# A change to a kernel

A Trainium2 kernel in Tile for eight cores. Each change is traced through the code before it is run; then its result is given, and at the end why.

## The inputs

From the reference program:

~~~python
kernel_name = 'mk_seq_preln_d1_jaxref_r8_f2696e'
_drawn_inputs = setup_float32
def setup_float32(seed: int=0):
    np.random.seed(seed)
    _w = jnp.asarray
    def _L0_attn_setup():
        import jax, jax.numpy as jnp
        import numpy as np
        NUM_HEADS = 16
        HIDDEN = 128
        HEAD = HIDDEN // NUM_HEADS
        key = jax.random.key(0)
        k1, k2 = jax.random.split(key)
        embeddings = jax.random.normal(k1, (4, 256, HIDDEN), dtype=jnp.float32)
        w_qkv = jax.random.normal(k2, (HIDDEN, 3 * HIDDEN), dtype=jnp.float32) * (1.0 / np.sqrt(HIDDEN))
        return {'embeddings': embeddings, 'w_qkv': w_qkv}
    _L0_attn_in = _L0_attn_setup()
    def _L0_ffn_setup():
        import jax, jax.numpy as jnp
        import numpy as np
        EPS = 1e-09
        key = jax.random.key(0)
        k1, k2, k3, k4 = jax.random.split(key, 4)
        B, T, H, D, E = (2, 256, 128, 128, 8)
        x = jax.random.normal(k1, (B, T, H), dtype=jnp.float32)
        gate_w = jax.random.normal(k2, (E, H), dtype=jnp.float32) * 0.02
        gate_up_proj = jax.random.normal(k3, (E, H, 2 * D), dtype=jnp.float32) * 0.02
        down_proj = jax.random.normal(k4, (E, D, H), dtype=jnp.float32) * 0.02
        return {'x': x, 'gate_w': gate_w, 'gate_up_proj': gate_up_proj, 'down_proj': down_proj}
    _L0_ffn_in = _L0_ffn_setup()
    _d = {'L0_attn_embeddings': _L0_attn_in['embeddings'], 'L0_attn_w_qkv': _L0_attn_in['w_qkv'], 'L0_ffn_gate_w': _L0_ffn_in['gate_w'], 'L0_ffn_gate_up_proj': _L0_ffn_in['gate_up_proj'], 'L0_ffn_down_proj': _L0_ffn_in['down_proj']}
    _x0 = _d['L0_attn_embeddings']
    _d['L0_attn_embeddings'] = jax.random.normal(jax.random.fold_in(jax.random.key(0), 1), (16, 512, 128), dtype=_x0.dtype)
    del _x0
    return _d
def setup_float32(seed=0):
    import zlib
    import numpy as np
    out = dict(_drawn_inputs(seed))
    spreads = {}
    factors = {'L0_ffn_gate_w': 8.0, 'L0_ffn_gate_up_proj': 8.0, 'L0_ffn_down_proj': 8.0}
    for name, (base, spread) in spreads.items():
        noise = np.random.default_rng([zlib.crc32(name.encode()), seed]).standard_normal(out[name].shape)
        drawn = base * np.exp(spread * noise) if base else spread * noise
        out[name] = jnp.asarray(drawn.astype(out[name].dtype))
    for name, factor in factors.items():
        out[name] = (out[name] * factor).astype(out[name].dtype)
    return out
def setup_inputs():
    return {k: jnp.asarray(v).astype(jnp.bfloat16) for k, v in setup_float32(0).items()}
~~~

## The kernel

This version passes the check below.

~~~python
import math
import concourse.bass as bass
from concourse import mybir
from concourse.masks import make_identity
F32 = mybir.dt.float32
BF16 = mybir.dt.bfloat16
ACT = mybir.ActivationFunctionType
ALU = mybir.AluOpType
AX = mybir.AxisListType
ENG = mybir.EngineType
NCORE = 8
H = 16
D = 8
HID = 128
NE = 8
SCALE = 1.0 / math.sqrt(128.0)
GROUPS = [list(range(8))]
F2MAX = 40.0
EPS = 1e-9
BLOCKS = [(0, 0, 2), (0, 2, 2), (1, 0, 2), (1, 2, 2)]
def input_shard_spec():
    return {"L0_attn_embeddings": (("core_a", "core_b", "hbm"), None, None)}
def kernel(tc, ins, outs):
    nc = tc.nc
    x_d = ins["L0_attn_embeddings"]
    w_d = ins["L0_attn_w_qkv"]
    gw_d = ins["L0_ffn_gate_w"]
    gu_d = ins["L0_ffn_gate_up_proj"]
    dp_d = ins["L0_ffn_down_proj"]
    out_d = outs[0]
    PSUM = bass.MemoryType.PSUM
    DRAM = bass.MemoryType.DRAM
    with (
        tc.tile_pool(name="const", bufs=1) as cp,
        tc.tile_pool(name="work", bufs=2) as wp,
        tc.tile_pool(name="pt", bufs=5) as pp,
        tc.tile_pool(name="dr", bufs=2, space=DRAM) as drp,
        tc.tile_pool(name="ps_s", bufs=2, space=PSUM) as ps_s,
        tc.tile_pool(name="ps_f", bufs=2, space=PSUM) as ps_f,
        tc.tile_pool(name="ps_o", bufs=1, space=PSUM) as ps_o,
        tc.tile_pool(name="ps_m", bufs=1, space=PSUM) as ps_m,
    ):
        x_sb = cp.tile([128, 2, 4, HID], BF16, name="x_sb")
        xr = x_d.rearrange("b (p t) h -> p b t h", t=4)
        nc.sync.dma_start(out=x_sb[:, 0], in_=xr[:, 0])
        w_sb = cp.tile([128, 384], BF16, name="w_sb")
        nc.scalar.dma_start(out=w_sb[:], in_=w_d[:, :])
        nc.sync.dma_start(out=x_sb[:, 1], in_=xr[:, 1])
        gw_sb = cp.tile([NE, HID], BF16, name="gw_sb")
        nc.sync.dma_start(out=gw_sb[:], in_=gw_d[:, :])
        gu_sb = cp.tile([128, NE, 256], BF16, name="gu_sb")
        nc.sync.dma_start(out=gu_sb[:], in_=gu_d.rearrange("e h q -> h e q"))
        dp_sb = cp.tile([128, NE, HID], BF16, name="dp_sb")
        nc.sync.dma_start(out=dp_sb[:], in_=dp_d.rearrange("e q h -> q e h"))
        warm = cp.tile([128, 512], BF16, name="warm")
        epsb = cp.tile([128, 1], F32, name="epsb")
        epsq = cp.tile([128, 1], F32, name="epsq")
        thr = cp.tile([1, 1], F32, name="thr")
        nhalf = cp.tile([128, 8], F32, name="nhalf")
        vaug = cp.tile([128, 2, 4, H, 9], BF16, name="vaug")
        vsafe = cp.tile([128, 2, 4, H, 9], BF16, name="vsafe")
        idb = cp.tile([128, 128], BF16, name="idb")
        idf = cp.tile([128, 128], F32, name="idf")
        mask = cp.tile([128, H], F32, name="mask")
        bd = cp.tile([128, H, D], F32, name="bd")
        xres = cp.tile([128, 2, 4, HID], F32, name="xres")
        nc.vector.memset(warm[:], 0.0)
        nc.vector.memset(epsb[:], 1e-5)
        nc.vector.memset(thr[:], -F2MAX)
        nc.vector.memset(nhalf[:], -0.5)
        nc.vector.memset(vaug[:, :, :, :, 8:9], 1.0)
        def head_select(t, pat):
            nc.gpsimd.memset(t, 1.0)
            nc.gpsimd.affine_select(
                out=t, in_=t, compare_op=ALU.is_ge, fill=0.0, base=0,
                pattern=[[-8, H]] + pat, channel_multiplier=1,
            )
            nc.gpsimd.affine_select(
                out=t, in_=t, compare_op=ALU.is_ge, fill=0.0, base=7,
                pattern=[[8, H]] + pat, channel_multiplier=-1,
            )
        head_select(mask[:], [])
        head_select(bd[:], [[0, D]])
        make_identity(nc, idb[:])
        nc.gpsimd.tensor_copy(xres[:, 0], x_sb[:, 0])
        nc.gpsimd.tensor_copy(xres[:, 1], x_sb[:, 1])
        kT = [cp.tile([128, 512], BF16, name=f"kT{b}") for b in range(2)]
        qT = [cp.tile([128, 512], BF16, name=f"qT{b}") for b in range(2)]
        qm = [[cp.tile([128, 512], BF16, name=f"qm{b}_{h}") for h in range(H)] for b in range(2)]
        xnT = [cp.tile([128, 512], BF16, name=f"xnT{b}") for b in range(2)]
        gwT = cp.tile([128, NE], F32, name="gwT")
        def warm_pe(n):
            for _ in range(n):
                wps = ps_s.tile([128, 512], F32, name="wps", tag="s")
                nc.tensor.matmul(wps[:], warm[:, 0:128], warm[:], start=True, stop=True)
        def guard_gram():
            gp = ps_f.tile([128, 2, 128], F32, name="gp", tag="f")
            for i in range(2):
                wi = w_sb[:, i * 128 : (i + 1) * 128]
                nc.tensor.matmul(gp[:, i], wi, wi, start=True, stop=True)
            g0 = wp.tile([128, 128], F32, name="g0")
            nc.scalar.copy(g0[:], gp[:, 0])
            return gp, g0
        def guard_norms(gp, g0):
            g1 = wp.tile([128, 128], F32, name="g1")
            nc.vector.tensor_tensor(out=g1[:], in0=g0[:], in1=gp[:, 1], op=ALU.mult)
            g2 = wp.tile([128, 128], F32, name="g2")
            gr = wp.tile([128, 1], F32, name="gr")
            nc.vector.scalar_tensor_tensor(
                out=g2[:], in0=g1[:], scalar=1.0, in1=bd[:].rearrange("p h d -> p (h d)"),
                op0=ALU.mult, op1=ALU.mult, accum_out=gr[:],
            )
            fp = ps_f.tile([1, H], F32, name="fp", tag="f")
            nc.tensor.matmul(fp[:], gr[:], mask[:], start=True, stop=True)
            return fp
        def guard_flag(fp):
            scr = wp.tile([1, H], F32, name="scr")
            flag = wp.tile([1, 1], F32, name="flag")
            nc.scalar.activation(scr[:], fp[:], ACT.Relu, bias=thr[:], accum_out=flag[:])
            return flag
        def safe_attention():
            sp = wp
            xnTs = cp.tile([128, 2, 512], BF16, name="xnTs")
            kTs = cp.tile([128, 2, 512], BF16, name="kTs")
            qTs = cp.tile([128, 2, 512], BF16, name="qTs")
            att = cp.tile([128, 2, 4, HID], F32, name="att")
            nc.gpsimd.memset(vsafe[:], 1.0)
            for b in range(2):
                for t in range(4):
                    xt = x_sb[:, b, t, :]
                    junk = sp.tile([128, HID], F32, name="junk")
                    xc = sp.tile([128, HID], F32, name="xc")
                    nm = sp.tile([128, 1], F32, name="nm")
                    var = sp.tile([128, 1], F32, name="var")
                    xn = sp.tile([128, HID], BF16, name="xns")
                    nc.scalar.activation(junk[:], xt, ACT.Copy, scale=-1.0 / HID, accum_out=nm[:])
                    nc.scalar.activation(xc[:], xt, ACT.Identity, bias=nm[:])
                    nc.scalar.activation(
                        junk[:], xc[:], ACT.Square, scale=1.0 / math.sqrt(HID), accum_out=var[:]
                    )
                    nc.gpsimd.tensor_scalar(var[:], var[:], 1e-5, None, op0=ALU.add)
                    nc.gpsimd.tensor_tensor(out=var[:], in0=var[:], in1=nhalf[:, 0:1], op=ALU.pow)
                    nc.gpsimd.tensor_scalar(xn[:], xc[:], var[:, 0:1], None, op0=ALU.mult)
                    tp = ps_m.tile([128, 128], BF16, name="tps", tag="m")
                    nc.tensor.transpose(tp[:], xn[:], idb[:])
                    nc.scalar.copy(xnTs[:, b, t * 128 : (t + 1) * 128], tp[:])
                for dst, c0 in ((qTs, 0), (kTs, 128)):
                    pr = ps_f.tile([128, 512], F32, name="prs", tag="f")
                    nc.tensor.matmul(
                        pr[:], w_sb[:, c0 : c0 + 128], xnTs[:, b, :], start=True, stop=True
                    )
                    nc.scalar.copy(dst[:, b, :], pr[:])
                vp = ps_f.tile([128, 4, H, D], F32, name="vps", tag="f")
                for t in range(4):
                    nc.tensor.matmul(
                        vp[:, t], xnTs[:, b, t * 128 : (t + 1) * 128], w_sb[:, 256:384],
                        start=True, stop=True,
                    )
                nc.scalar.copy(vsafe[:, b, :, :, 0:8], vp[:])
            with tc.For_i(0, H, 1) as h:
                for b in range(2):
                    qh = sp.tile([128, 512], BF16, name="qhs")
                    mh = sp.tile([128, 1], F32, name="mhs")
                    vh = sp.tile([128, 4, 9], BF16, name="vhs")
                    oh = sp.tile([128, 4, D], F32, name="ohs")
                    nc.gpsimd.tensor_copy(mh[:], mask[:, bass.ds(h, 1)])
                    nc.gpsimd.tensor_copy(vh[:], vsafe[:, b, :, bass.ds(h, 1), :])
                    nc.gpsimd.tensor_scalar(qh[:], qTs[:, b, :], mh[:, 0:1], None, op0=ALU.mult)
                    for t in range(4):
                        s_ps = ps_f.tile([128, 512], F32, name="sps", tag="f")
                        nc.tensor.matmul(
                            s_ps[:], qh[:, t * 128 : (t + 1) * 128], kTs[:, b, :],
                            start=True, stop=True,
                        )
                        sc = sp.tile([128, 512], F32, name="scs")
                        nc.scalar.mul(sc[:], s_ps[:], SCALE)
                        ng = sp.tile([128, 1], F32, name="ngs")
                        nc.vector.tensor_reduce(out=ng[:], in_=sc[:], op=ALU.max, axis=AX.X)
                        nc.vector.tensor_scalar(ng[:], ng[:], -1.0, None, op0=ALU.mult)
                        p = sp.tile([128, 512], BF16, name="pss")
                        nc.scalar.activation(p[:], sc[:], ACT.Exp, bias=ng[:])
                        tp = ps_m.tile([128, 512], BF16, name="tps", tag="m")
                        for kc in range(4):
                            ks = slice(kc * 128, (kc + 1) * 128)
                            nc.tensor.transpose(tp[:, ks], p[:, ks], idb[:])
                        pT = sp.tile([128, 512], BF16, name="pTs")
                        nc.scalar.copy(pT[:], tp[:])
                        op = ps_o.tile([128, 9], F32, name="ops", tag="o")
                        for kc in range(4):
                            nc.tensor.matmul(
                                op[:], pT[:, kc * 128 : (kc + 1) * 128], vh[:, kc, :],
                                start=(kc == 0), stop=(kc == 3),
                            )
                        dr = sp.tile([128, 1], F32, name="drs")
                        nc.vector.reciprocal(dr[:], op[:, 8:9])
                        nc.vector.tensor_scalar(
                            oh[:, t, :], op[:, 0:8], dr[:, 0:1], None, op0=ALU.mult
                        )
                    nc.gpsimd.tensor_copy(
                        att[:, b].rearrange("p t (h d) -> p t h d", d=D)[:, :, bass.ds(h, 1), :],
                        oh[:].unsqueeze(2),
                    )
            nc.gpsimd.tensor_tensor(out=xres[:], in0=xres[:], in1=att[:], op=ALU.add)
            nc.gpsimd.memset(w_sb[:], 0.0)
        def ln_stats(src, nt):
            st = wp.tile([128, nt, 6], F32, name=f"st{nt}")
            mv = wp.tile([128, nt, 2], F32, name=f"mv{nt}")
            for t in range(nt):
                nc.vector.bn_stats(st[:, t, :], src[:, t, :])
            for t in range(nt):
                nc.vector.bn_aggr(mv[:, t, :], st[:, t, :])
            return mv
        def ln_rstd_pool(mv, nt):
            rs = wp.tile([128, nt], F32, name=f"rs{nt}")
            nc.gpsimd.tensor_scalar(rs[:], mv[:, :, 1], 1e-5, None, op0=ALU.add)
            nc.gpsimd.tensor_tensor(out=rs[:], in0=rs[:], in1=nhalf[:, :nt], op=ALU.pow)
            return rs
        def ln_rstd_act(mv, nt):
            rs = wp.tile([128, nt], F32, name=f"rs{nt}")
            nc.scalar.activation(rs[:], mv[:, :, 1], ACT.Sqrt, bias=epsb[:])
            nc.vector.reciprocal(rs[:], rs[:])
            return rs
        def ln_apply(xn, src, mv, rs, t, eng):
            eng.tensor_scalar(
                xn, src, mv[:, t, 0:1], rs[:, t : t + 1], op0=ALU.subtract, op1=ALU.mult
            )
        class StageA:
            def __init__(self, b):
                self.b = b
            def stats(self):
                self.mv = ln_stats(x_sb[:, self.b], 4)
            def rstd(self):
                self.rs = (ln_rstd_act if self.b == 0 else ln_rstd_pool)(self.mv, 4)
            def apply(self):
                self.xn = wp.tile([128, 4, HID], BF16, name="xn")
                for t in (0, 2, 1, 3) if self.b == 0 else range(4):
                    ln_apply(
                        self.xn[:, t, :], x_sb[:, self.b, t, :], self.mv, self.rs, t,
                        nc.gpsimd if self.b == 0 and t >= 2 else nc.vector,
                    )
            def trans(self):
                tp = ps_m.tile([128, 512], BF16, name="tp", tag="m")
                for t in range(4):
                    nc.tensor.transpose(tp[:, t * 128 : (t + 1) * 128], self.xn[:, t, :], idb[:])
                self.tp = tp
            def trans_copy(self):
                nc.vector.tensor_copy(xnT[self.b][:], self.tp[:])
            def qk(self):
                b = self.b
                self.qp = ps_m.tile([128, 512], F32, name="qp", tag="m")
                nc.tensor.matmul(self.qp[:], w_sb[:, 0:128], xnT[b][:], start=True, stop=True)
                self.kp = ps_f.tile([128, 512], F32, name="kp", tag="f")
                nc.tensor.matmul(self.kp[:], w_sb[:, 128:256], xnT[b][:], start=True, stop=True)
            def q_copy(self, sl):
                nc.vector.tensor_copy(qT[self.b][:, sl], self.qp[:, sl])
            def k_copy(self, copy, sl):
                copy(kT[self.b][:, sl], self.kp[:, sl])
            def v(self):
                self.vp = ps_f.tile([128, 4, H, D], F32, name="vp", tag="f")
                for t in range(4):
                    nc.tensor.matmul(
                        self.vp[:, t], xnT[self.b][:, t * 128 : (t + 1) * 128], w_sb[:, 256:384],
                        start=True, stop=True,
                    )
            def v_copy(self):
                nc.vector.tensor_copy(vaug[:, self.b, :, :, 0:8], self.vp[:])
        LO, HI, ALL = slice(0, 256), slice(256, 512), slice(0, 512)
        def make_mask(b, h, eng, sl):
            eng.tensor_scalar(
                qm[b][h][:, sl], qT[b][:, sl], mask[:, h : h + 1], 1.0, op0=ALU.mult, op1=ALU.mult
            )
        def attn_slot(blk, i, o_ps):
            b, t0, nt = BLOCKS[blk]
            q0, nq = t0 * 128, nt * 128
            nh = 2 // nt
            heads = [i * nh + j for j in range(nh)]
            s_ps = ps_s.tile([128, nh, 4, nq], F32, name=f"s_ps{nt}", tag="s")
            for j, h in enumerate(heads):
                for kc in range(4):
                    nc.tensor.matmul(
                        s_ps[:, j, kc], kT[b][:, kc * 128 : (kc + 1) * 128],
                        qm[b][h][:, q0 : q0 + nq], start=True, stop=True,
                    )
            p = pp.tile([128, nh, 4, nq], BF16, name=f"p{nt}", tag="p")
            nc.scalar.activation(p[:], s_ps[:], ACT.Exp, scale=SCALE)
            def pv():
                for j, h in enumerate(heads):
                    for qt in range(nt):
                        for kc in range(4):
                            nc.tensor.matmul(
                                o_ps[:, qt, h, :], p[:, j, kc, qt * 128 : (qt + 1) * 128],
                                vaug[:, b, kc, h, :],
                                start=(h == 0 and qt == 0 and kc == 0), stop=(kc == 3),
                                skip_group_check=True,
                            )
            return pv
        class Post:
            def __init__(self, blk, o_ps, last):
                self.b, self.t0, self.nt = BLOCKS[blk]
                self.o_ps, self.last = o_ps, last
                self.tok = self.nt * 128
                self.ne = 2 // self.nt
                self.gu, self.gs, self.gm, self.tbs = {}, {}, {}, {}
            def norm(self):
                nt, o_ps = self.nt, self.o_ps
                rec = wp.tile([128, nt, H], F32, name=f"rec{nt}")
                nc.vector.reciprocal(rec[:], o_ps[:, :, :, 8])
                ctx = wp.tile([128, nt, H, D], F32, name=f"ctx{nt}")
                nc.vector.tensor_tensor(
                    out=ctx[:], in0=o_ps[:, :, :, 0:8],
                    in1=rec[:].unsqueeze(3).to_broadcast([128, nt, H, D]), op=ALU.mult,
                )
                self.x1 = wp.tile([128, nt, HID], F32, name=f"x1{nt}", bufs=3)
                nc.vector.tensor_tensor(
                    out=self.x1[:], in0=ctx[:].rearrange("p t h d -> p t (h d)"),
                    in1=xres[:, self.b, self.t0 : self.t0 + nt, :], op=ALU.add,
                )
                self.mv = ln_stats(self.x1, nt)
                self.rs = ln_rstd_pool(self.mv, nt)
            def ln2(self):
                nt = self.nt
                self.h2 = h2 = wp.tile([128, nt, HID], F32, name=f"h2{nt}")
                for t in range(nt):
                    ln_apply(h2[:, t, :], self.x1[:, t, :], self.mv, self.rs, t, nc.vector)
            def ln2_t(self, ts):
                nt, h2 = self.nt, self.h2
                if 0 in ts:
                    self.hp = ps_m.tile([128, nt * 128], F32, name=f"hp{nt}", tag="m")
                hp = self.hp
                for t in ts:
                    nc.tensor.transpose(hp[:, t * 128 : (t + 1) * 128], h2[:, t, :], idf[:])
                if nt - 1 in ts:
                    self.h2T32 = wp.tile([128, nt * 128], F32, name=f"h2T32{nt}")
                    nc.vector.tensor_copy(self.h2T32[:], hp[:])
                    self.h2T = wp.tile([128, nt * 128], BF16, name=f"h2T{nt}")
                    nc.vector.tensor_copy(self.h2T[:], self.h2T32[:])
            def logits(self, ts):
                nt = self.nt
                bc = [128, nt, NE]
                if 0 in ts:
                    self.lg = ps_m.tile([128, nt, NE], F32, name=f"lg{nt}", tag="m")
                lg = self.lg
                for t in ts:
                    nc.tensor.matmul(
                        lg[:, t, :], self.h2T32[:, t * 128 : (t + 1) * 128], gwT[:],
                        start=True, stop=True,
                    )
                if nt - 1 not in ts:
                    return
                mx = wp.tile([128, nt], F32, name=f"mx{nt}")
                nc.vector.tensor_reduce(out=mx[:], in_=lg[:], op=ALU.max, axis=AX.X)
                self.sh = wp.tile(bc, F32, name=f"sh{nt}")
                nc.vector.tensor_tensor(
                    out=self.sh[:], in0=lg[:], in1=mx[:].unsqueeze(2).to_broadcast(bc),
                    op=ALU.subtract,
                )
            def rexp(self):
                self.pe = wp.tile([128, self.nt, NE], F32, name=f"pe{self.nt}")
                nc.scalar.activation(self.pe[:], self.sh[:], ACT.Exp)
            def route(self):
                nt, pe = self.nt, self.pe
                bc = [128, nt, NE]
                top = wp.tile([128, nt, 8], F32, name=f"top{nt}")
                for t in range(nt):
                    nc.vector.max(out=top[:, t, :], in_=pe[:, t, :])
                sm = wp.tile([128, nt], F32, name=f"sm{nt}")
                nc.vector.tensor_reduce(out=sm[:], in_=pe[:], op=ALU.add, axis=AX.X)
                e2 = wp.tile([128, nt], F32, name=f"e2{nt}")
                nc.vector.tensor_tensor(
                    out=e2[:], in0=top[:, :, 0], in1=top[:, :, 1], op=ALU.add
                )
                nc.vector.memset(top[:, :, 2:8], -1.0)
                nc.vector.scalar_tensor_tensor(
                    out=sm[:], in0=sm[:], scalar=EPS, in1=e2[:], op0=ALU.mult, op1=ALU.add
                )
                rem = wp.tile(bc, F32, name=f"rem{nt}")
                for t in range(nt):
                    nc.vector.match_replace(
                        out=rem[:, t, :], in_to_replace=top[:, t, :],
                        in_values=pe[:, t, :], imm_value=0.0,
                    )
                nc.vector.scalar_tensor_tensor(
                    out=sm[:], in0=sm[:], scalar=EPS, in1=e2[:], op0=ALU.mult, op1=ALU.add
                )
                sel = wp.tile(bc, F32, name=f"sel{nt}")
                nc.vector.tensor_tensor(out=sel[:], in0=pe[:], in1=rem[:], op=ALU.subtract)
                nc.vector.reciprocal(sm[:], sm[:])
                self.r = wp.tile([128, NE, nt], BF16, name=f"r{nt}")
                nc.vector.scalar_tensor_tensor(
                    out=self.r[:].rearrange("p e t -> p t e"), in0=sel[:], scalar=0.5,
                    in1=sm[:].unsqueeze(2).to_broadcast(bc),
                    op0=ALU.mult, op1=ALU.mult,
                )
                self.c = wp.tile([128, NE, self.tok], BF16, name=f"c{nt}")
            def rbc_dma(self):
                nt = self.nt
                rt = ps_f.tile([NE * nt, 128], BF16, name=f"rt{nt}", tag="f")
                nc.tensor.transpose(rt[:], self.r[:].rearrange("p e t -> p (e t)"), idb[:])
                rts = wp.tile([NE * nt, 128], BF16, name=f"rts{nt}")
                nc.vector.tensor_copy(rts[:], rt[:])
                rd = drp.tile([NE * nt, 128], BF16, name=f"rd{nt}")
                nc.sync.dma_start(out=rd[:], in_=rts[:])
                self.rb = wp.tile([128, NE, self.tok], BF16, name=f"rb{nt}")
                nc.sync.dma_start(
                    out=self.rb[:].rearrange("p e q -> p (e q)"),
                    in_=rd[:].rearrange("a q -> (a q)").unsqueeze(0).to_broadcast([128, NE * self.tok]),
                )
            def rbc_pe(self):
                nt = self.nt
                per = NE // nt
                self.rb = wp.tile([128, NE, self.tok], BF16, name=f"rb{nt}")
                for i in range(nt):
                    es = slice(i * per, (i + 1) * per)
                    rb = ps_s.tile([128, per, self.tok], F32, name=f"rbp{nt}", tag="s")
                    for e in range(per):
                        for t in range(nt):
                            nc.tensor.matmul(
                                rb[:, e, t * 128 : (t + 1) * 128],
                                self.r[:, i * per + e, t : t + 1].to_broadcast([128, 128]), idb[:],
                                start=True, stop=True,
                            )
                    nc.scalar.copy(self.rb[:, es, :], rb[:])
            def gu_mm(self, i, w, gu=None):
                ne, tok = self.ne, self.tok
                if w == 0:
                    if gu is None:
                        gu = ps_f.tile([128, 2, ne, tok], F32, name=f"gu{self.nt}", tag="f")[:]
                    self.gu[i] = gu
                for j in range(ne):
                    nc.tensor.matmul(
                        self.gu[i][:, w, j], gu_sb[:, i * ne + j, w * 128 : (w + 1) * 128],
                        self.h2T[:], start=True, stop=True,
                    )
            def glu_mul(self, i):
                ne, tok, gu = self.ne, self.tok, self.gu[i]
                if i % 2 == 0:
                    self.gs[i // 2] = wp.tile([128, 2, ne, tok], BF16, name="gs", tag="gs", bufs=4)
                    self.gm[i // 2] = wp.tile([128, 2, ne, tok], BF16, name="gm", tag="gm", bufs=4)
                gs, gm = self.gs[i // 2][:, i % 2], self.gm[i // 2][:, i % 2]
                nc.vector.tensor_copy(gs, gu[:, 0])
                nc.vector.tensor_tensor(out=gm, in0=gs, in1=gu[:, 1], op=ALU.mult)
            def glu(self, j):
                ne, tok = self.ne, self.tok
                th = wp.tile([128, 2, ne, tok], BF16, name="th", tag="th", bufs=3)
                nc.scalar.activation(th[:], self.gs[j][:], ACT.Tanh, scale=0.5)
                self.tbs[j] = wp.tile([128, 2, ne, tok], BF16, name="tb", tag="tb", bufs=6)
                nc.vector.scalar_tensor_tensor(
                    out=self.tbs[j][:], in0=th[:], scalar=1.0, in1=self.gm[j][:],
                    op0=ALU.add, op1=ALU.mult,
                )
            def group(self, i, gu=None):
                self.gu_mm(i, 0, gu)
                self.gu_mm(i, 1, gu)
                self.glu_mul(i)
                if i % 2:
                    self.glu(i // 2)
            def scale(self, i, eng):
                n = 2 * self.ne
                sl = slice(i * n, (i + 1) * n)
                eng.tensor_tensor(
                    out=self.c[:, sl, :], in0=self.tbs[i][:].rearrange("p a e q -> p (a e) q"),
                    in1=self.rb[:, sl, :], op=ALU.mult,
                )
            def down(self):
                for t in range(self.nt):
                    self.down_mm(t, 0, NE)
                self.emit()
            def down_part(self, i0, i1):
                for i in range(i0, min(i1, self.nt * NE)):
                    self.down_mm(i // NE, i % NE, i % NE + 1)
            def down_mm(self, t, e0, e1):
                nt = self.nt
                if t == 0 and e0 == 0:
                    pool, tag = (ps_s, "s") if self.last else (ps_m, "m")
                    self.dn = pool.tile([128, nt, HID], F32, name=f"dn{nt}", tag=tag)
                for e in range(e0, e1):
                    nc.tensor.matmul(
                        self.dn[:, t, :], self.c[:, e, t * 128 : (t + 1) * 128], dp_sb[:, e, :],
                        start=(e == 0), stop=(e == NE - 1),
                    )
            def emit(self):
                nt, dn = self.nt, self.dn
                ob = wp.tile([128, nt * HID], BF16, name=f"ob{nt}")
                nc.vector.tensor_tensor(
                    out=ob[:], in0=self.x1[:].rearrange("p t h -> p (t h)"),
                    in1=dn[:].rearrange("p t h -> p (t h)"), op=ALU.add,
                )
                every = wp.tile([128, NCORE, nt * HID], BF16, name=f"every{nt}")
                with tc.collective(replica_groups=GROUPS, shared_outs=[every[:]], sems=1) as cc:
                    (recv,) = cc.sems
                    inc = cc.remote_dma_broadcast_einops(
                        every[:], ob[:], remote_sem=recv, repeat="R p f -> S p R f"
                    )
                    cc.wait_inc(recv, inc, acquire=[every[:]])
                ov = out_d.rearrange("(r b) (p t) h -> b p r t h", b=2, t=4)
                nc.sync.dma_start(
                    out=ov[self.b, :, :, self.t0 : self.t0 + nt, :],
                    in_=every[:].rearrange("p r (t h) -> p r t h", h=HID),
                )
        a0, a1 = StageA(0), StageA(1)
        with tc.manual_schedule():
            nc.scalar.activation(epsq[:], epsb[:], ACT.Sqrt)
            warm_pe(5)
            gp, g0 = guard_gram()
            warm_pe(3)
            a0.stats()
            fp = guard_norms(gp, g0)
            a0.rstd()
            flag = guard_flag(fp)
            warm_pe(1)
            a0.apply()
            a0.trans()
        unsafe = nc.values_load(
            flag[:].bitcast(mybir.dt.int32), engines=(ENG.PE, ENG.Activation, ENG.DVE, ENG.Pool, ENG.SP)
        )
        with tc.If(unsafe > 0):
            safe_attention()
        slots = [(blk, i) for blk in range(len(BLOCKS)) for i in range(8 * BLOCKS[blk][2])]
        pending = []
        sched = {}
        hold = set()
        def at(s, f, pri=1):
            sched.setdefault(s, []).append((pri, f))
        def run_at(s):
            for _, f in sorted(sched.pop(s, []), key=lambda e: e[0]):
                f()
        def gw():
            gwp = ps_m.tile([128, NE], BF16, name="gwp", tag="m")
            nc.tensor.transpose(gwp[:], gw_sb[:], idb[0:NE, 0:NE])
            nc.vector.tensor_copy(gwT[:], gwp[:])
        with tc.manual_schedule():
            warm_pe(2)
            a0.trans_copy()
            a0.qk()
            warm_pe(2)
            a0.k_copy(nc.scalar.copy, LO)
            a0.k_copy(nc.scalar.copy, HI)
            a0.q_copy(LO)
            make_mask(0, 0, nc.vector, LO)
            make_mask(0, 1, nc.vector, LO)
            make_identity(nc, idf[:])
            at(0, lambda: (a0.v(), a0.q_copy(HI), make_mask(0, 2, nc.vector, LO), make_mask(0, 3, nc.vector, LO), a0.v_copy()))
            for h in range(4, H):
                at(h - 3, lambda h=h: make_mask(0, h, nc.vector, LO))
            at(1, a1.stats)
            at(2, a1.rstd)
            at(4, a1.apply)
            at(5, a1.trans)
            at(6, a1.trans_copy)
            at(7, a1.qk)
            at(8, lambda: a1.q_copy(ALL))
            at(9, lambda: a1.k_copy(nc.vector.tensor_copy, ALL))
            at(10, a1.v)
            at(11, a1.v_copy)
            at(12, gw)
            for h in range(H):
                at(3 + h // 2, lambda h=h: make_mask(0, h, nc.gpsimd, HI))
                at(11 + h, lambda h=h: make_mask(1, h, nc.gpsimd, ALL))
            for s, (blk, i) in enumerate(slots):
                nt = BLOCKS[blk][2]
                if i == 0:
                    o_ps = ps_o.tile([128, nt, H, 9], F32, name=f"o_ps{nt}", tag="o")
                pv = attn_slot(blk, i, o_ps)
                pending.append(pv)
                n = 0 if s in hold else 1 if len(pending) < 4 else 2
                while n and len(pending) > 2:
                    pending.pop(0)()
                    n -= 1
                run_at(s)
                if i == 8 * nt - 1 and blk < len(BLOCKS) - 1:
                    P = Post(blk, o_ps, nt == 1)
                    hold.update({s + 3, s + 4})
                    at(s + 2, P.norm, 0)
                    at(s + 5, P.ln2, 0)
                    at(s + 7, lambda P=P: P.ln2_t(list(range(P.nt))), 0)
                    for t in range(nt):
                        at(s + 9 + t, lambda P=P, t=t: P.logits([t]), 0)
                    at(s + 10, P.rexp)
                    at(s + 13, P.route, 2)
                    nu = 4 * nt
                    for g in range(nu):
                        k = s + 9 + (5 * g) // 4
                        at(k, lambda P=P, g=g: (P.gu_mm(g, 0), P.gu_mm(g, 1), P.glu_mul(g)))
                        if g % 2:
                            at(k + 2, lambda P=P, g=g: P.glu(g // 2))
                    if blk == len(BLOCKS) - 2 and nt == 2:
                        P.last = True
                        at(s + 15, P.rbc_dma)
                        for g in range(nu // 2):
                            at(s + 20, lambda P=P, g=g: P.scale(g, nc.vector), 3)
                        at(s + 21, P.down, 3)
                    elif nt == 2:
                        at(s + 16, P.rbc_dma)
                        for g in range(nu // 2):
                            at(s + 22 + g, lambda P=P, g=g: P.scale(g, nc.gpsimd))
                        for j in range(4):
                            at(s + 28 + j, lambda P=P, j=j: P.down_part(4 * j, 4 * j + 4))
                        at(s + 32, P.emit)
                    else:
                        at(s + 11, P.rbc_pe)
                        for g in range(nu // 2):
                            at(s + 12 + g, lambda P=P, g=g: P.scale(g, nc.vector))
                        at(s + 12 + nu // 2, P.down)
            s += 1
            P = Post(len(BLOCKS) - 1, o_ps, True)
            nu = 4 * P.nt
            at(s, lambda: [pv() for pv in pending], 0)
            at(s, P.norm, 0)
            at(s + 1, P.ln2, 0)
            at(s + 1, lambda: P.ln2_t(list(range(P.nt))), 0)
            at(s + 2, lambda: P.logits(list(range(P.nt))))
            at(s + 3, P.rexp)
            for g in range(nu):
                at(s + 2 + g, lambda g=g: P.group(g), 0)
            at(s + 4, P.route)
            at(s + 5, P.rbc_pe)
            for g in range(nu // 2):
                at(s + 2 + nu + g, lambda g=g: P.scale(g, nc.vector))
            at(s + 2 + nu + nu // 2, P.down)
            for s in sorted(sched):
                run_at(s)
~~~

## The check

Each version is built for the chip and then run in the instruction-level simulator with its race detector on. The run must end, and the outputs must be finite and agree with the reference within bounds. A version can fail by a data race, a semaphore race, a deadlock, NaN or inf, wrong values, a read of memory that it has not written, or a refusal by the build. The simulator fills memory that was never written with NaN and refuses most reads of bytes that still belong to an earlier tile. Tile gives a tile its slot at its first write; tiles of one tag take their slots in the order in which the code first writes them, while other ready work may be reordered; a deadlock over slots is found when the kernel is built.

## Change 1, to the kernel above

~~~diff
--- before.py
+++ after.py
@@ -17,7 +17,7 @@
 GROUPS = [list(range(8))]
 F2MAX = 40.0
 EPS = 1e-9
-BLOCKS = [(0, 0, 2), (0, 2, 2), (1, 0, 2), (1, 2, 2)]
+BLOCKS = [(0, 0, 2), (0, 2, 2), (1, 0, 2), (1, 2, 1), (1, 3, 1)]
 def input_shard_spec():
     return {"L0_attn_embeddings": (("core_a", "core_b", "hbm"), None, None)}
 def kernel(tc, ins, outs):
@@ -394,7 +394,7 @@
                 self.c = wp.tile([128, NE, self.tok], BF16, name=f"c{nt}")
             def rbc_dma(self):
                 nt = self.nt
-                rt = ps_f.tile([NE * nt, 128], BF16, name=f"rt{nt}", tag="f")
+                rt = ps_m.tile([NE * nt, 128], BF16, name=f"rt{nt}", tag="m")
                 nc.tensor.transpose(rt[:], self.r[:].rearrange("p e t -> p (e t)"), idb[:])
                 rts = wp.tile([NE * nt, 128], BF16, name=f"rts{nt}")
                 nc.vector.tensor_copy(rts[:], rt[:])
@@ -407,11 +407,11 @@
                 )
             def rbc_pe(self):
                 nt = self.nt
-                per = NE // nt
+                per = 4 // nt
                 self.rb = wp.tile([128, NE, self.tok], BF16, name=f"rb{nt}")
-                for i in range(nt):
+                for i in range(NE // per):
                     es = slice(i * per, (i + 1) * per)
-                    rb = ps_s.tile([128, per, self.tok], F32, name=f"rbp{nt}", tag="s")
+                    rb = ps_f.tile([128, per, self.tok], F32, name=f"rbp{nt}", tag="f")
                     for e in range(per):
                         for t in range(nt):
                             nc.tensor.matmul(
@@ -448,12 +448,28 @@
                     out=self.tbs[j][:], in0=th[:], scalar=1.0, in1=self.gm[j][:],
                     op0=ALU.add, op1=ALU.mult,
                 )
-            def group(self, i, gu=None):
-                self.gu_mm(i, 0, gu)
-                self.gu_mm(i, 1, gu)
-                self.glu_mul(i)
-                if i % 2:
-                    self.glu(i // 2)
+            def wide(self, j):
+                ne, tok = 2 * self.ne, self.tok
+                gu = ps_s.tile([128, 2, ne, tok], F32, name=f"guw{self.nt}", tag="s")
+                for w in range(2):
+                    for e in range(ne):
+                        nc.tensor.matmul(
+                            gu[:, w, e], gu_sb[:, j * ne + e, w * 128 : (w + 1) * 128],
+                            self.h2T[:], start=True, stop=True,
+                        )
+                th = wp.tile([128, ne, tok], BF16, name="thw", tag="thw", bufs=2)
+                nc.scalar.activation(th[:], gu[:, 0], ACT.Tanh, scale=0.5)
+                ub = wp.tile([128, ne, tok], BF16, name="ubw", tag="ubw", bufs=2)
+                nc.scalar.copy(ub[:], gu[:, 1])
+                ta = wp.tile([128, ne, tok], BF16, name="taw", tag="taw", bufs=2)
+                nc.vector.scalar_tensor_tensor(
+                    out=ta[:], in0=th[:], scalar=1.0, in1=gu[:, 0], op0=ALU.add, op1=ALU.mult
+                )
+                tb = wp.tile([128, 2, self.ne, tok], BF16, name="tb", tag="tb", bufs=6)
+                self.tbs[j] = tb
+                nc.vector.tensor_tensor(
+                    out=tb[:].rearrange("p a e q -> p (a e) q"), in0=ta[:], in1=ub[:], op=ALU.mult
+                )
             def scale(self, i, eng):
                 n = 2 * self.ne
                 sl = slice(i * n, (i + 1) * n)
@@ -471,7 +487,7 @@
             def down_mm(self, t, e0, e1):
                 nt = self.nt
                 if t == 0 and e0 == 0:
-                    pool, tag = (ps_s, "s") if self.last else (ps_m, "m")
+                    pool, tag = (ps_o, "o") if self.last else (ps_m, "m")
                     self.dn = pool.tile([128, nt, HID], F32, name=f"dn{nt}", tag=tag)
                 for e in range(e0, e1):
                     nc.tensor.matmul(
@@ -519,6 +535,8 @@
         pending = []
         sched = {}
         hold = set()
+        late = []
+        LATE = max(i for i, blk in enumerate(BLOCKS[:-1]) if blk[2] == 2)
         def at(s, f, pri=1):
             sched.setdefault(s, []).append((pri, f))
         def run_at(s):
@@ -568,9 +586,15 @@
                     n -= 1
                 run_at(s)
                 if i == 8 * nt - 1 and blk < len(BLOCKS) - 1:
-                    P = Post(blk, o_ps, nt == 1)
+                    P = Post(blk, o_ps, blk >= LATE)
                     hold.update({s + 3, s + 4})
                     at(s + 2, P.norm, 0)
+                    if nt == 1:
+                        at(s + 5, P.ln2, 0)
+                        at(s + 8, lambda P=P: P.ln2_t([0]), 2)
+                        at(s + 9, lambda P=P: P.logits([0]), 0)
+                        late.append(P)
+                        continue
                     at(s + 5, P.ln2, 0)
                     at(s + 7, lambda P=P: P.ln2_t(list(range(P.nt))), 0)
                     for t in range(nt):
@@ -579,43 +603,44 @@
                     at(s + 13, P.route, 2)
                     nu = 4 * nt
                     for g in range(nu):
-                        k = s + 9 + (5 * g) // 4
+                        k = s + 9 + ((7 * g) // 4 if blk < LATE else g)
                         at(k, lambda P=P, g=g: (P.gu_mm(g, 0), P.gu_mm(g, 1), P.glu_mul(g)))
                         if g % 2:
                             at(k + 2, lambda P=P, g=g: P.glu(g // 2))
-                    if blk == len(BLOCKS) - 2 and nt == 2:
-                        P.last = True
-                        at(s + 15, P.rbc_dma)
-                        for g in range(nu // 2):
-                            at(s + 20, lambda P=P, g=g: P.scale(g, nc.vector), 3)
-                        at(s + 21, P.down, 3)
-                    elif nt == 2:
+                    if blk >= LATE:
+                        at(s + 16, P.rbc_dma)
+                        late.append(P)
+                    else:
                         at(s + 16, P.rbc_dma)
                         for g in range(nu // 2):
                             at(s + 22 + g, lambda P=P, g=g: P.scale(g, nc.gpsimd))
                         for j in range(4):
                             at(s + 28 + j, lambda P=P, j=j: P.down_part(4 * j, 4 * j + 4))
                         at(s + 32, P.emit)
-                    else:
-                        at(s + 11, P.rbc_pe)
-                        for g in range(nu // 2):
-                            at(s + 12 + g, lambda P=P, g=g: P.scale(g, nc.vector))
-                        at(s + 12 + nu // 2, P.down)
-            s += 1
-            P = Post(len(BLOCKS) - 1, o_ps, True)
-            nu = 4 * P.nt
-            at(s, lambda: [pv() for pv in pending], 0)
-            at(s, P.norm, 0)
-            at(s + 1, P.ln2, 0)
-            at(s + 1, lambda: P.ln2_t(list(range(P.nt))), 0)
-            at(s + 2, lambda: P.logits(list(range(P.nt))))
-            at(s + 3, P.rexp)
-            for g in range(nu):
-                at(s + 2 + g, lambda g=g: P.group(g), 0)
-            at(s + 4, P.route)
-            at(s + 5, P.rbc_pe)
-            for g in range(nu // 2):
-                at(s + 2 + nu + g, lambda g=g: P.scale(g, nc.vector))
-            at(s + 2 + nu + nu // 2, P.down)
-            for s in sorted(sched):
-                run_at(s)
+            for k in sorted(sched):
+                run_at(k)
+            for pv in pending:
+                pv()
+        P = Post(len(BLOCKS) - 1, o_ps, True)
+        P.norm()
+        P.ln2()
+        P.ln2_t(list(range(P.nt)))
+        P.logits(list(range(P.nt)))
+        P.rexp()
+        for j in range(2 * P.nt):
+            P.wide(j)
+        P.route()
+        P.rbc_pe()
+        for Q in late[::-1]:
+            if Q.nt == 1:
+                Q.rexp()
+                for j in range(2):
+                    Q.wide(j)
+                Q.route()
+                Q.rbc_pe()
+            for j in range(2 * Q.nt):
+                Q.scale(j, nc.vector)
+            Q.down()
+        for j in range(2 * P.nt):
+            P.scale(j, nc.vector)
+        P.down()
~~~

### Trace

1. The diff, hunk by hunk.
   - `BLOCKS`: five blocks. Batch 1's last 256 tokens become two blocks with nt=1.
   - `rbc_dma`: `rt` moves from tag "f" to tag "m" (`ps_m`, one slot).
   - `rbc_pe`: `per = 4 // nt`, `NE // per` trips, tile `rb` on tag "f".
   - `group` goes and `wide` comes: tag "s" for `gu`, new SBUF tags thw, ubw, taw (2 slots each), shared tag "tb" (6 slots).
   - `down_mm`: the last blocks' `dn` goes to tag "o" of `ps_o`.
   - `late` and `LATE` are added.
   - Loop: nt=1 gets a short schedule, the gu spacing is new, and block 2 only reaches `rbc_dma`.
   - The tail is rewritten, with `P = Post(...)` at the indentation of the `with`, so outside `tc.manual_schedule()`.

2. Blocks and slots. Block slots are 0-15, 16-31, 32-47, 48-55 and 56-63. `LATE` is the largest index below 4 with nt=2, so 2. Blocks 2, 3 and 4 have `last` true. With nt=1, nh=2, and heads `[2i, 2i+1]` for i=0..7 cover 16. Block 3 reads q columns 256..383 and block 4 reads 384..511, so every token is covered once.

3. PSUM sizes. `s_ps1` is 2·4·128·4 = 4096 B, two banks, like `s_ps2`. `guw1` is [128,2,4,128] F32, also 4096 B; `gu[:, 0]` fills one bank and `gu[:, 1]` the other. `rbp1` is 4·128·4 = 2048 B, one bank. `dn2` is 1024 B, less than `o_ps2`. `rt` is small. The total stays 4+2+1+1 = 8 banks.

4. Can the single "o" slot lock in the loop? For block 3 (s=55), two `pv`s remain after slot 55. Slot 56 issues that of 54, and slot 57 that of 55, before `run_at(57)` runs `norm`. Slots 58 and 59 are held; slot 60 issues block 4's first `pv`, the first write of the new `o_ps`. Block 2 goes likewise: norm at 49, first write at 52. At slots 52 and 60, five p tiles are live against `bufs=5`, and two `pv`s follow. The order holds.

5. Does `rt` on "m" cut into another live "m" tile?
   - Block 1 (s=31) opens `dn2` at slot 59 through `down_part`, ends it at 62, and emits at 63.
   - Block 2 (s=47) uses `hp` at 54 and `lg` at 56 and 57; its `rbc_dma` is at 63. Both slot-63 entries have pri 1, and the sort is stable. `emit` was inserted at s=31, `rbc_dma` at s=47, so `emit` runs first and releases `dn2`.
   - Block 3's `ln2_t` at 63 has pri 2 and follows; its `logits` is at 64.
   - One block earlier: block 0's `dn2` spans 43-47, block 1's `lg` is at 40-41 and its `rt` at 47 after `emit`. Block 0's `rt` at 31 meets nothing.
   No interleave is found.

6. gu spacing. Block 0 gives k = 24,25,27,29,31,32,34,36; `glu` at 27,31,34,38; scales at 37..40, where `glu(3)` at 38 precedes `scale(3)` at 40. Block 1: `glu` at 43,47,50,54, scales 53..56. Block 2: gu at 56..63, `glu` at 59,61,63 and 65, the last run by `for k in sorted(sched)`. Its `h2T` comes at 54, and `route` at 60 follows `rexp` at 57. Each producer precedes its reader.

7. Operands in `wide`. ne=4 there; experts are j·4+e for j=0,1, covering 8. `ta` takes `th` from SBUF and `gu[:, 0]` from PSUM, one PSUM input. `tb` is [128,2,2,128], rearranged to [128,4,128], matching `ta` and `ub`. The value is g(1+tanh(g/2))·u; `route` carries the 0.5. ScalarE and VectorE both read bank 0; the Trainium skill's PSUM page calls that a collision when simultaneous, but Tile orders two engines on one bank of a tensor. Each matmul is a closed group, so a later `start=True` clears bits and keeps data.

8. `rbc_pe` with nt=1: per=4, two trips, `es` 0..3 and 4..7, all of `rb` written. `scale` uses n=4, two trips, all of `c`. `down` reads 8 experts after that.

9. Does "tb" lock? Block 2 leaves four live tiles, since its scales are in the tail. P's two `wide` calls make six, the limit. Then `late[::-1]` takes block 3 first, and its `wide(0)` wants a seventh slot, while the code that frees one (block 2's `scale`) stands later. In strict program order VectorE would wait for ever.
   The tail, however, stands outside `manual_schedule`, so ready work may pass blocked work. Is block 2's `scale` ready without block 3? It reads `tbs` (done), reads `rb2` (DMA from `rbc_dma`) and writes `c2`, whose oldest slot block 0 gave up with its `down` at 46. It needs neither `dn` nor any tile of block 3. So four scales can run early and free four slots, enough for block 3's two. The cycle is broken by `Q.scale(j, nc.vector)` being independent.

10. Other tags in the tail. thw, ubw and taw hold two each; P's pair goes free when its `tb`s are written. On "s", P's two `guw` tiles are read before Q's two. On "f", four `rbp` tiles pass through two slots, each freed by `nc.scalar.copy`. On "o", block 4's `o_ps` is freed by `P.norm`; then `dn` of blocks 3, 2 and 4 follow, each freed by its `emit`, and no earlier one needs a later one. nt=1 tags have only blocks 3 and 4 as users, against two slots or more.

11. Accumulation outside the manual region. `down` for block 2 has two groups in one bank, t=0 and then t=1. Were t=1's `start=True` moved between t=0's matmuls, partial sums would be lost. Tile's bank-level tracking gives two TensorE instructions on one bank queue order, so program order is kept.

12. SBUF. New nt=1 tags (`every1`, `rb1`, `c1` at about 4 KiB each, smaller ones, and 6 KiB for thw, ubw, taw) add about 24 KiB to roughly 150 KiB. The 208 KiB limit is far off.

13. Collectives. There are five instead of four; `every2` has three users, fewer than before, and `every1` two. Each still waits with `cc.wait_inc(recv, inc, acquire=[every[:]])`. All cores run one program, and the "o" slot serialises the VectorE adds in the tail's three emits. `ov` slices for t0=2 and 3, width 1, match `every1`.

14. Removed code. `group` had only the old tail as caller. The old tail's flush of `pending` is replaced by `for pv in pending: pv()`, before `P.norm`. `P` in stored lambdas is bound by default argument.

15. Weighing. The riskiest new access is the seventh "tb" tile, a possible slot deadlock; it closes by block 2's `Q.scale(j, nc.vector)`, ready early in the freely scheduled tail. If the scheduler did not look past the blocked write, D would be met at build. The rest traces clean. The forecast is a pass.

Verdict before the run: it passes the check (chance of passing: 70 in 100).

### Result

The version passed the check.

## Why change 1 passed

A near version deadlocked:

~~~text
concourse.bass_interp.DeadlockException: Deadlock detected!
Tile hp1_2146 (needed by I-2147, InstMatmult from kernel.py::331) is waiting for a slot of tag 'm' of pool 'ps_m' (bufs=1); all of that tag's slots are held by dn2_2014.
If the tiles on a line above must be live at the same time, raise bufs= for their tag or give some of them another tag.
Core 0, ins I-2149, InstTensorCopy from kernel.py::334 deadlocked waiting for instruction I-2147, InstMatmult from kernel.py::331 to complete in instruction I-2149
Core 0, ins I-2151, InstTensorCopy from kernel.py::336 deadlocked waiting for instruction I-2149, InstTensorCopy from kernel.py::334 to complete in instruction I-2151
[cut]
~~~

From that version to this one:

~~~diff
--- before.py
+++ after.py
@@ -592,6 +592,6 @@
                     if nt == 1:
                         at(s + 5, P.ln2, 0)
-                        at(s + 7, lambda P=P: P.ln2_t([0]), 0)
-                        at(s + 8, lambda P=P: P.logits([0]), 0)
+                        at(s + 8, lambda P=P: P.ln2_t([0]), 2)
+                        at(s + 9, lambda P=P: P.logits([0]), 0)
                         late.append(P)
                         continue
@@ -609,5 +609,5 @@
                             at(k + 2, lambda P=P, g=g: P.glu(g // 2))
                     if blk >= LATE:
-                        at(s + 15, P.rbc_dma)
+                        at(s + 16, P.rbc_dma)
                         late.append(P)
                     else:
~~~

The place where the version could most easily have broken is the single slot of tag "m" around slots 59 to 63. Block 1 ends at slot 31, so its `dn2` is opened by `down_part` at 59, filled through 62 and read by `P.emit` at 63.

In the near version, block 3 (ending at slot 55) ran `ln2_t` at `s + 7`, slot 62, with priority 0. That put `hp1` before the last `down_part` and before `emit`. The message shows this cycle: `hp1_2146` waits for the slot held by `dn2_2014`, whose release lies behind it in the written order.

The version that passes has `at(s + 8, lambda P=P: P.ln2_t([0]), 2)`, slot 63 behind priority 1, and moves `logits` to 64. At its old slot 63 with priority 0, `logits` would also have preceded `emit`.

`rbc_dma` moves from 62 to 63, where the stable sort in `run_at` leaves it after `emit`, which was registered earlier. At 62 `rt` would likely have met the same cycle; the message names only `hp1`.

The rule comes from the code and the message: inside `tc.manual_schedule()`, with `bufs=1`, no use of one "m" tile may be queued on its engine behind the next tile's first write, or behind an instruction that waits for that write. The build finds this cycle, so no program reaches a chip.

The trace in hindsight. The forecast was right. Step 5 decided it: it placed `dn2` at 59 to 62 with `emit` at 63, put `emit` before `rbc_dma` by the stable sort, and put `ln2_t` after both by priority 2. The recount agrees.



Step 15 ranked the seventh "tb" tile above this one. The near version shows that the "m" order was the place that had broken. The pass settles step 9's doubt, that block 2's scales could not free "tb" slots in time. Steps 9 and 11 leaned on how the builder orders work outside `tc.manual_schedule()`. The simulator accepts that order; nothing about the chip follows.

To carry over. When a change moves a tile onto a one-slot tag inside a manually ordered schedule, compute the slot number and priority of every user of that tag. Check that the last read of each tile is written before the next tile's first write, ties within one slot included.
